# A change to a kernel

A Trainium2 kernel in raw Bass. Each change is traced through the code before it is run; then its result is given, and at the end why.

## The inputs

From the reference program:

~~~python
kernel_name = 'mk_flamingo_gated_d4_seqx_r8_aca9c9'
~~~

The reference program's inputs, by name, type and shape:

~~~text
x: float32 [16, 128, 128]
ctx_768: float32 [16, 77, 96]
g_xattn: float32 [4]
g_ffn: float32 [4]
L0_xattn_wq: float32 [128, 128]
L0_xattn_bq: float32 [128]
L0_xattn_wk: float32 [96, 128]
L0_xattn_bk: float32 [128]
L0_xattn_wv: float32 [96, 128]
L0_xattn_bv: float32 [128]
L0_xattn_wo: float32 [128, 128]
L0_xattn_bo: float32 [128]
L0_ffn_uzman_embeddings: float32 [8, 128]
L0_ffn_W1: float32 [8, 128, 512]
L0_ffn_b1: float32 [8, 512]
L0_ffn_W2: float32 [8, 512, 128]
L0_ffn_b2: float32 [8, 128]
L0_ffn_onbellek_durumu: float32 [8]
L1_xattn_Wq: float32 [128, 1024]
L1_xattn_Wk: float32 [96, 1024]
L1_xattn_Wv: float32 [96, 1024]
L1_xattn_Wo: float32 [1024, 128]
L1_xattn_bo: float32 [128]
L1_ffn_gate_w: float32 [128, 8]
L1_ffn_gate_b: float32 [8]
L1_ffn_expert_w: float32 [8, 128, 128]
L1_ffn_expert_b: float32 [8, 128]
L2_xattn_Wq: float32 [128, 128]
L2_xattn_bq: float32 [128]
L2_xattn_Wk: float32 [96, 128]
L2_xattn_bk: float32 [128]
L2_xattn_Wv: float32 [96, 128]
L2_xattn_bv: float32 [128]
L2_ffn_rms_w: float32 [128]
L2_ffn_gate_w: float32 [8, 128]
L2_ffn_W1: float32 [8, 128, 512]
L2_ffn_b1: float32 [8, 512]
L2_ffn_W2: float32 [8, 512, 128]
L2_ffn_b2: float32 [8, 128]
L3_xattn_Wq: float32 [128, 128]
L3_xattn_bq: float32 [128]
L3_xattn_Wk: float32 [96, 128]
L3_xattn_bk: float32 [128]
L3_xattn_Wv: float32 [96, 128]
L3_xattn_bv: float32 [128]
L3_xattn_Wo: float32 [128, 128]
L3_xattn_bo: float32 [128]
L3_ffn_W_fc: float32 [512, 128]
L3_ffn_ln_w: float32 [512]
L3_ffn_ln_b: float32 [512]
L3_ffn_W_proj: float32 [128, 512]
~~~

## The kernel

This version passes the check below. Parts that the changes do not touch are left out, as marked.

~~~python
from contextlib import ExitStack
import concourse.bass as bass
import numpy as np
from concourse import mybir
F32 = mybir.dt.float32
F32R = mybir.dt.float32r
ALU = mybir.AluOpType
ACT = mybir.ActivationFunctionType
AX = mybir.AxisListType
P = 128
B = 16
D = 128
SK = 77
SP = 78
DC = 96
GB = 4
NG = B // GB
GT = GB * P
# ... lines 19 to 24 left out
E = 8
HID = 512
NC_HID = HID // P
WCH = 2048
# ... lines 29 to 33 left out
C_NB = C_NA + 33
C_UP = C_NB + 33
# ... lines 36 to 65 left out
def build(nc, a, out):
    ctx = ExitStack()
    with ctx:
        def sem(name):
            return ctx.enter_context(nc.semaphore(name))
        def sems(prefix, *names):
            return type(prefix, (), {n: sem(f"{prefix}_{n}") for n in names})
        ps = ctx.enter_context(nc.psum_tensor("banks", [P, 8, 512], F32))
        top = [(nc.sbuf_base + 63) // 64 * 64]
        def place(name, shape, dt=F32, at=None):
            size = int(np.prod(shape[1:])) * 4
            offset = top[0] if at is None else at[0]
            t = nc.alloc_sbuf_tensor_at(name, shape, dt, offset=offset)
            size = (size + 63) // 64 * 64
            if at is None:
                top[0] += size
            else:
                at[0] += size
                at[1] = max(at[1], at[0])
            return t
# ... lines 86 to 88 left out
        xhi = place("xhi", [P, GT], F32R)
        xlo = place("xlo", [P, GT], F32R)
# ... lines 91 to 101 left out
        ones2 = place("ones2", [64, GT], F32R)
# ... lines 103 to 116 left out
        rraw = place("rraw", [P, 16])
# ... lines 118 to 120 left out
        rowb = place("rowb", [P, E])
        b2rep = place("b2rep", [GB * E, D])
        b2m_at = [top[0], top[0]]
        b2m = place("b2m", [GB * E, GB, D])
        b1 = place("b1", [P, E * NC_HID])
        rmsw = place("rmsw", [P, 1])
        cw = place("cw", [P, GB, E])
        cT = place("cT", [GB * E, P])
        cwT = [nc.alloc_sbuf_tensor_at("cwT_hi", [E, GT], F32R, offset=b2m_at[0]), place("cwT_lo", [E, GT], F32R)]
        sel = place("sel", [E, E], F32R)
# ... lines 131 to 137 stand in the diff
        lregion = [top[0], lend]
        v8 = place("v8", [P, GB * H * P + P], F32, lregion)
        top[0] = lregion[1]
        wregion = [top[0], top[0]]
        wb = [place("wb_hi", [P, 8, WCH // 2], F32R, wregion), place("wb_lo", [P, 8, WCH // 2], F32R, wregion)]
        wend = wregion[1]
        wregion = [top[0], wend]
        wo1 = place("wo1", [P, C1, D], F32, wregion)
        q1 = place("q1", [P, C1, GT], F32, wregion)
# ... lines 147 to 149 left out
        wregion = [top[0], wend]
# ... lines 151 to 157 left out
        top[0] = wend
        rden = place("rden", [P, H])
        s0 = top[0]
# ... lines 161 to 176 left out
        q2 = [place("q2_hi", [P, GT], F32R, s), place("q2_lo", [P, GT], F32R, s)]
# ... lines 178 to 183 left out
        acc = place("acc", [P, GT], F32, s)
        yw = [place("yw0", [P, GT], F32, s), place("yw1", [P, GT], F32, s)]
# ... lines 186 to 190 left out
        hgT = place("hgT", [P, 2, 4, P], F32, s)
        assert s[1] <= nc.sbuf_usable_end, (s[1], nc.sbuf_usable_end)
        print("SBUF used", s[1], "of", nc.sbuf_usable_end)
        ld = sems("loaded", "const", "x", "xrest", "ctx", "gate", "a", "r", "raw0", "raw1", "l1raw", "l1", "b", "l3")
        su = sems("setup", "braw", "zero", "dve", "tanh", "pe", "scratch", "plink", "vlink")
# ... lines 196 to 202 stand in the diff
        h1 = sems("head128", "w", "ctx", "qmm", "qhi", "q", "kmm", "khi", "k", "vmm", "v", "s", "max", "t", "nT",
                  "st", "exp", "o", "x", "big", "link")
        mx = sems("mixed", "w", "r", "d", "e", "c", "ct_mm", "ct", "b_mm", "xb", "o", "half", "x", "link")
        tn = sems("ternary", "sum", "gamma", "w", "wT_mm", "wT", "h", "act", "var", "rstd", "norm", "t_mm", "t",
                  "y", "x", "link")
        wr = sems("split", "big", "l1")
# ... lines 209 to 212 left out
        def f32(ap):
            return ap.bitcast(F32)
# ... lines 215 to 222 left out
        class Link:
            def __init__(self, eng, s_, per, step=0):
                self.eng, self.sem, self.per, self.step, self.n = eng, s_, per, step, 0
            def mark(self, ins):
                self.n += 1
                ins.then_inc(self.sem, 1)
            def wait(self, back=0):
                assert self.n > back
                self.eng.wait_ge(self.sem, self.step * self.per + self.n - back)
            def link(self, ins):
                self.mark(ins)
                self.wait()
            def end(self):
                assert self.n == self.per, (self.n, self.per)
        N_A = 9
        @block.sync
        def _(sp):
# ... lines 240 to 251 left out
            def load_experts(layer, i):
# ... lines 253 to 256 left out
                sp.dma_start(raw[i % 2][:, :].rearrange("p (e h) -> p e h", e=n), src)\
                  .then_inc((ld.raw0, ld.raw1)[i % 2], 16)
# ... lines 259 to 265 left out
            sp.dma_start(tg[:, 0, :], row(a["g_xattn"]).to_broadcast([P, 4])).then_inc(ld.gate, 16)
            sp.dma_start(tg[:, 1, :], row(a["g_ffn"]).to_broadcast([P, 4])).then_inc(ld.gate, 16)
            sp.dma_start(emb[:, 0, :], a["L0_ffn_uzman_embeddings"]).then_inc(ld.r, 16)
            sp.dma_start(rowb[:, :], row(a["L0_ffn_onbellek_durumu"]).to_broadcast([P, E])).then_inc(ld.r, 16)
# ... lines 270 to 284 left out
            sp.dma_start(raw[0][:, :], a["L1_xattn_Wq"]).then_inc(ld.l1raw, 16)
            for i, n in enumerate(("L1_xattn_Wk", "L1_xattn_Wv")):
                sp.wait_ge(wr.l1, i + 1)
                sp.dma_start(raw[0][0:DC, :], a[n]).then_inc(ld.l1raw, 16)
# ... lines 289 to 294 left out
            sp.dma_start(rraw[:, 0:E], a["L1_ffn_gate_w"]).then_inc(ld.r, 16)
            sp.dma_start(rowb[:, :], row(a["L1_ffn_gate_b"]).to_broadcast([P, E])).then_inc(ld.r, 16)
# ... lines 297 to 330 left out
        def _(pool):
            def rsqrt_front(n):
                pool.wait_ge(fr.var, n + 1)
                pool.tensor_tensor(rstd[:, :], vv[:, :], const[:, C_HALF:C_HALF + GB], ALU.pow).then_inc(fr.rstd, 1)
            def split_chunk(src, rows, hi, lo, links, done_, count):
                pool.tensor_copy(hi, src).then_inc(su.plink, 1)
                pool.wait_ge(su.plink, links)
                pool.tensor_tensor(lo, src, f32(hi), ALU.subtract).then_inc(done_, 1)
            def keys(G, b):
                if b == 0:
                    pool.wait_ge(h8.lo, 8 * G + 8)
# ... lines 342 to 346 left out
            def normalise(hs, G, b):
                for half in range(2):
                    pool.wait_ge(hs.rden, 2 * (4 * G + b) + half + 1)
                    e_ = sh[b % 2][:, 2 * half:2 * half + 2, :, :].rearrange("p u h t -> p (u h) t")
                    r_ = rd[b % 2][:, 8 * half:8 * half + 8].unsqueeze(2).to_broadcast([P, 8, SK])
# ... lines 352 to 370 left out
            for g in range(NG):
                rsqrt_front(g + 1)
                keys(g, 0)
                for b in range(GB):
# ... lines 375 to 377 left out
                    if b < 2:
                        i = 2 * g + b
                        pool.wait_ge((ld.raw0, ld.raw1)[b], 16 * (g + 1))
                        split_chunk(raw[b][:, :], P, wb[0][:, i, :], wb[1][:, i, :], i + 1, wr.big, i + 1)
            pool.wait_ge(ff.w_ss, 1)
            pool.tensor_tensor(emb_s[:, 1:2], emb_s[:, 0:1], const[0:E, C_PLUS:C_PLUS + 1], ALU.pow).then_inc(ff.w_rt, 1)
            def lengths(n):
                pool.wait_ge(ff.nn, n + 1)
                pool.tensor_tensor(rs[:, 1, :], rs[:, 0, :], const[:, C_PLUS:C_PLUS + GB], ALU.pow).then_inc(ff.rn, 1)
            def gather(G, experts_):
                for e in experts_:
                    pool.wait_ge(ff.yw, 8 * G + e + 1)
                    if e > 1:
                        pool.wait_ge(ff.acc, 7 * G + e - 1)
                    pool.tensor_tensor(acc[:, :], acc[:, :], yw[e % 2][:, :], ALU.add).then_inc(ff.acc, 1)
            lengths(0)
            for g in range(NG):
# ... lines 395 to 405 stand in the diff
            with pool.Fori(0, NG) as g:
                rsqrt_front(g + 2 * NG + 1)
                for b in range(GB):
                    normalise(h64, g, b)
            with pool.Fori(0, NG) as g:
                rsqrt_front(g + 3 * NG + 1)
            wait_done(pool, "mx", 1)
            pool.memset(v2[:, :, D:D + 1], 1.0).then_inc(su.scratch, 1)
            values_scratch()
# ... lines 415 to 423 stand in the diff
                rsqrt_front(g + 6 * NG + 1)
                keys(g + NG, 0)
                for b in range(GB):
                    if b < GB - 1:
                        keys(g + NG, b + 1)
# ... lines 429 to 434 left out
        def _(act):
            def copy(o_, i_, **kw):
                return act.activation(o_, i_, ACT.Copy, **kw)
            def front(n):
                act.wait_ge(fr.xt, n + 1)
                copy(xhi[:, :], ps[:, 7, :]).then_inc(fr.hi, 1)
            def attend(hs, G, scale, outputs):
# ... lines 442 to 446 left out
                for i in range(GB + 2):
# ... lines 448 to 451 left out
                    if 1 <= i <= GB:
                        for u in range(4):
                            act.wait_ge(hs.t, 4 * (4 * G + i - 1) + u + 1)
                            copy(prob[0:SK, u, :], ps[0:SK, 2 + u, :]).then_inc(hs.pT, 1)
                    if i < GB:
                        exps(i, (2, 3))
            def heads8(run, phase):
                def prepare(g):
                    G = g + NG * run
                    for u in range(8):
                        act.wait_ge(h8.mm, 8 * G + u + 1)
                        bank = ps[:, u % 6, :]
                        if u < 4:
                            copy(q[:, u, :, :].rearrange("p b t -> p (b t)"), bank,
                                 scale=const[:, C_CQ:C_CQ + 1]).then_inc(h8.hi, 1)
                        else:
                            copy(k[:, u - 4, :, :].rearrange("p b t -> p (b t)"), bank[:, 0:GB * SP],
                                 scale=const[:, C_CK:C_CK + 1]).then_inc(h8.hi, 1)
                    front(g + NG * phase + 1)
                    act.wait_ge(h8.v_mm, G + 1)
                    for b in range(GB):
                        blocks = v8[:, b * H * P:b * H * P + H * (P + D8)].rearrange("p (h w) -> p h w", w=P + D8)
                        ins = copy(blocks[0:SK, :, 0:D8],
                                   ps[0:SK, 6, b * P:b * P + P].rearrange("p (h d) -> p h d", h=H))
                    ins.then_inc(h8.v, 1)
                def outputs(G, b):
                    act.wait_ge(h8.o, 4 * G + b + 1)
                    copy(oT8[:, :], ps[:, 6, 0:P]).then_inc(h8.oT, 1)
                prepare(0)
                with act.Fori(0, NG - 1) as g:
                    attend(h8, g + NG * run, D8 ** -0.5, outputs)
                    prepare(g + 1)
                attend(h8, NG - 1 + NG * run, D8 ** -0.5, outputs)
            def experts(run, phase, func):
                def tanh(n):
# ... lines 487 to 492 stand in the diff
                        act.wait_ge(ff.o, 8 * G + e + 1)
                        if e >= 3:
                            act.wait_ge(ff.acc, 7 * G + e - 2)
                        act.activation(yw[e % 2][:, :] if e else acc[:, :], ps[:, 4 + e % 2, :], ACT.Identity,
                                       bias=b2T[:, e:e + 1]).then_inc(ff.y, 1)
                    for u in range(E * NC_HID):
# ... lines 499 to 515 stand in the diff
                        act.wait_ge(h64.qmm, 8 * g + c + 1)
                        copy(q1[:, c, :], ps[:, c % 4, :]).then_inc(h64.q, 1)
                    for i in range(2 * GB):
                        act.wait_ge(h64.vmm, 8 * g + i + 1)
                        copy(v1[0:SK, i // 2, 8 * (i % 2):8 * (i % 2) + 8, :].rearrange("p h d -> p (h d)"),
                             ps[0:SK, i % 4, :]).then_inc(h64.v, 1)
                    front(g + 2 * NG + 1)
                def outputs(g, b):
                    for half in range(2):
                        act.wait_ge(h64.o, 2 * (4 * g + b) + half + 1)
                        copy(oT[:, 4 * half:4 * half + 4, :].rearrange("p c t -> p (c t)"), ps[:, 6 + half, :])\
# ... lines 527 to 532 left out
            def mixed():
                with act.Fori(0, NG) as g:
                    act.wait_ge(mx.d, g + 1)
                    act.activation(rt[:, 3, :, :], rt[:, 2, :, :], ACT.Exp).then_inc(mx.e, 1)
                    front(g + 3 * NG + 1)
            def head128():
                with act.Fori(0, NG) as g:
                    act.wait_ge(h1.qmm, g + 1)
                    copy(q2[0][:, :], ps[:, 0, :]).then_inc(h1.qhi, 1)
                    act.wait_ge(h1.kmm, g + 1)
                    copy(k2[0][:, :, :].rearrange("p b t -> p (b t)"), ps[:, 1, 0:GB * SP]).then_inc(h1.khi, 1)
                    act.wait_ge(h1.vmm, g + 1)
                    copy(v2[:, :, 0:D], ps[0:SK, 2, :].rearrange("p (b d) -> p b d", b=GB)).then_inc(h1.v, 1)
                    front(g + 4 * NG + 1)
                    act.wait_ge(h1.st, g + 1)
                    act.activation(prob[0:SK, 0, :], ps[0:SK, 5, :], ACT.Exp).then_inc(h1.exp, 1)
            def ternary():
                with act.Fori(0, NG) as g:
# ... lines 551 to 553 left out
                    front(g + 7 * NG + 1)
# ... lines 555 to 560 left out
            act.wait_ge(ld.gate, 32)
            act.activation(tg[:, :, :], tg[:, :, :], ACT.Tanh).then_inc(su.tanh, 1)
# ... lines 563 to 583 left out
        def _(pe):
# ... lines 585 to 589 left out
            def front(n):
                pe.wait_ge(fr.xn, n + 1)
                for t in range(GB):
                    ins = pe.transpose(ps[:, 7, t * P:t * P + P], xn[:, t, :], idn)
                ins.then_inc(fr.xt, 1)
# ... lines 595 to 626 left out
            def heads8(run, phase):
# ... lines 628 to 630 left out
                def blocks(g):
                    G = g + NG * run
                    pe.wait_ge(fr.lo, g + NG * phase + 1)
                    pe.wait_ge(h8.ctx, G + 1)
                    for u in range(8):
                        if u >= 6:
                            pe.wait_ge(h8.lo, 8 * G + u - 5)
                        cols = slice(4 * (u % 4), 4 * (u % 4) + 4)
                        if u < 4:
                            o_ = ps[:, u % 6, :]
# ... lines 641 to 656 left out
                def scores(G, b, u):
                    if b == 0 and u == 0:
                        pe.wait_ge(h8.lo, 8 * G + 8)
# ... lines 660 to 684 left out
            def experts(run, phase):
# ... lines 686 to 688 left out
                else:
                    pe.wait_ge(ff.w_ss, 2)
                for j in range(1 if run else 2):
                    ins = pe.transpose(ps[:, 6, 8 * j:8 * j + E], emb[:, 2 * j, :], const[0:E, C_ID:C_ID + E])
                ins.then_inc(ff.w_mm, 1)
# ... lines 694 to 696 left out
                else:
                    pe.wait_ge(wr.big, 8)
                def logits(n_):
                    pe.wait_ge(fr.lo, n_ + 1)
                    n = E if run else 2 * E
# ... lines 702 to 707 stand in the diff
                    R = g + (NG + 1) * run
                    def up(e):
                        for c in range(NC_HID):
                            u = e * NC_HID + c
                            if u >= 4:
                                pe.wait_ge(ff.act, 32 * G + u - 3)
                            split3(ps[:, u % 4, :],
# ... lines 715 to 724 stand in the diff
                        o_ = ps[:, 4 + e % 2, :]
                        for c in range(NC_HID):
                            w_ = [z[:, 4 + e // 2, (4 * (e % 2) + c) * P:(4 * (e % 2) + c) * P + P] for z in wb]
                            pe.matmul(o_, w_[0], hhi[e % 2][:, c, :], start=(c == 0), stop=False)
                            pe.matmul(o_, w_[1], hhi[e % 2][:, c, :], start=False, stop=False)
# ... lines 730 to 749 stand in the diff
                        ins = pe.transpose(ps[:, 7, t * P:t * P + P], acc[:, t * P:t * P + P], idn)
                    ins.then_inc(ff.sum, 1)
            def heads64():
                wait_done(pe, "ff", 1)
                pe.wait_ge(ld.l1, 32)
                pe.wait_ge(wr.l1, 4)
                pe.wait_ge(su.scratch, 4)
                def blocks(g):
                    pe.wait_ge(fr.lo, g + 2 * NG + 1)
                    pe.wait_ge(h64.ctx, g + 1)
                    ct = tuple(c_[0:DC, :, :].rearrange("p b t -> p (b t)") for c_ in (chi, clo))
                    for c in range(C1):
# ... lines 762 to 766 left out
                        split3(ps[:, 4 + c % 2, 0:GB * SP], tuple(w_[0:DC, 1, c * P:c * P + P] for w_ in l1w), ct)\
# ... lines 768 to 775 left out
                def scores(g, b, u):
                    if b == 0 and u == 0:
                        pe.wait_ge(h64.k, 8 * g + 8)
                        pe.wait_ge(h64.v, 8 * g + 8)
                        pe.wait_ge(fr.lo, g + 2 * NG + 2)
# ... lines 781 to 808 left out
            def mixed():
                wait_done(pe, "h64", 1)
                pe.wait_ge(mx.w, 1)
                with pe.Fori(0, NG) as g:
                    pe.wait_ge(fr.lo, g + 3 * NG + 1)
# ... lines 814 to 823 left out
                    pe.transpose(ps[0:GB * E, 6, 0:P], cw[:, :, :].rearrange("p t e -> p (t e)"), idn)\
                        .then_inc(mx.ct_mm, 1)
                    half_(0)
                    pe.wait_ge(mx.ct, g + 1)
# ... lines 828 to 831 left out
            def head128():
# ... lines 833 to 835 left out
                with pe.Fori(0, NG) as g:
                    pe.wait_ge(fr.lo, g + 4 * NG + 1)
# ... lines 838 to 857 left out
                    for b in range(GB):
                        o_ = ps[0:SK, 5, b * P:b * P + P]
# ... lines 860 to 870 left out
            def ternary():
# ... lines 872 to 881 left out
                with pe.Fori(0, NG) as g:
                    pe.wait_ge(fr.lo, g + 7 * NG + 1)
                    for t in range(GB):
                        w_ = wf[:, :, :].rearrange("p c h -> p (c h)")
                        pe.matmul(ps[:, t, :], xhi[:, t * P:t * P + P], w_, start=True, stop=False)
                        pe.matmul(ps[:, t, :], xlo[:, t * P:t * P + P], w_, start=False, stop=True).then_inc(tn.h, 1)
# ... lines 888 to 916 left out
        def _(dve):
            def over(ap, n=E):
                return ap.unsqueeze(2).to_broadcast([P, GB, n])
            def along(col, n=E):
                return const[:, col:col + n].unsqueeze(1).to_broadcast([P, GB, n])
# ... lines 922 to 935 left out
            def front_a(gn, n):
                lk = Link(dve, fr.link, 11, n)
                for t in range(GB):
                    lk.mark(dve.bn_stats(st[:, t, :], x[:, bass.ds(gn * GB + t, 1), :].rearrange("p o d -> p (o d)")))
                variance(lk, st, D, mv[:, :, 0], mv[:, :, 1])
                dve.tensor_scalar(vv[:, :], mv[:, :, 1], const[:, bass.ds(n + C_NA, 1)], const[:, bass.ds(n + C_NB, 1)],
                                  ALU.mult, ALU.add).then_inc(fr.var, 1)
                lk.end()
            def front_b(gn, n):
                dve.wait_ge(fr.rstd, n + 1)
# ... lines 946 to 948 left out
                ins.then_inc(fr.xn, 1)
            def front_c(n):
                dve.wait_ge(fr.hi, n + 1)
                dve.tensor_tensor(xlo[:, :], ps[:, 7, :], f32(xhi[:, :]), ALU.subtract).then_inc(fr.lo, 1)
            def stage(lk, g, rows, s_):
# ... lines 954 to 956 left out
                dve.tensor_tensor(clo[0:rows, :, :], c_, f32(chi[0:rows, :, :]), ALU.subtract).then_inc(s_, 1)
            sl = Link(dve, su.vlink, 0)
            def add_to_x(tile_, w, in_, scalar, s_):
                xt = x[:, bass.ds(tile_, w), :].rearrange("p o d -> p (o d)")
                dve.scalar_tensor_tensor(out=xt, in0=in_, scalar=scalar, in1=xt, op0=ALU.mult, op1=ALU.add).then_inc(s_, 1)
            def attend(hs, G, add, prepare=None):
                for i in range(GB + 2):
                    if i < GB:
                        n = 4 * (4 * G + i)
                        for pair in range(2):
# ... lines 967 to 971 left out
                            for u in (2 * pair, 2 * pair + 1):
                                s_ = ps[:, u % 2, 0:4 * SP].rearrange("p (h t) -> p h t", h=4)[:, :, 0:SK]
                                dve.wait_ge(hs.max, n + u + 1)
                                dve.tensor_tensor(sh[i % 2][:, u, :, :], s_,
                                                  top_s[:, 4 * u:4 * u + 4].unsqueeze(2).to_broadcast([P, 4, SK]),
                                                  ALU.subtract).then_inc(hs.sub, 1)
# ... lines 978 to 991 left out
            def heads8_weights(run):
# ... lines 993 to 1004 left out
                dve.tensor_tensor(wq[1][:, :, 0:3, :], rep(a_raw[:, 0, :], P), f32(wq[0][:, :, 0:3, :]), ALU.subtract)
                dve.tensor_tensor(wk[1][0:K1, :, 0:3, :], rep(a_raw[:, 1, :], K1), f32(wk[0][0:K1, :, 0:3, :]),
                                  ALU.subtract)
                dve.tensor_tensor(wv[1][0:K1, :], a_raw[0:K1, 2, :], f32(wv[0][0:K1, :]), ALU.subtract)
                dve.tensor_tensor(bq2[32:64, :, 0:3, :], rep(a_bq[:, :], 64)[32:64], f32(bq2[32:64, :, 0:3, :]),
                                  ALU.subtract).then_inc(h8.w, 1)
            def heads8(run, phase):
                layer = 3 * run
                heads8_weights(run)
                def blocks(g):
                    G = g + NG * run
                    n = g + NG * phase + 1
                    gn = next_group(g)
                    lk = Link(dve, h8.link, 1, G)
                    stage(lk, g, DC + 1, h8.ctx)
                    lk.end()
                    front_a(gn, n)
                    for u in range(8):
                        dve.wait_ge(h8.hi, 8 * G + u + 1)
                        t_, m, w = (q, C_MQ, GT) if u < 4 else (k, C_MK, GB * SP)
                        t_ = t_[:, u % 4, :, :].rearrange("p b t -> p (b t)")
                        dve.scalar_tensor_tensor(out=t_, in0=ps[:, u % 6, 0:w], scalar=const[:, m:m + 1], in1=f32(t_),
                                                 op0=ALU.mult, op1=ALU.add).then_inc(h8.lo, 1)
                        if u == 3:
                            front_b(gn, n)
                def add(G, b):
# ... lines 1031 to 1033 left out
                front_c(NG * phase + 1)
                with dve.Fori(0, NG - 1) as g:
                    attend(h8, g + NG * run, add, lambda: blocks(g + 1))
                    front_c(g + NG * phase + 2)
                attend(h8, NG - 1 + NG * run, add)
            def second_biases(s_):
                dve.tensor_tensor(b2m[:, :, :], b2rep[:, :].unsqueeze(1).to_broadcast([GB * E, GB, D]),
                                  const[0:GB * E, C_TM:C_TM + GB].unsqueeze(2).to_broadcast([GB * E, GB, D]),
                                  ALU.mult).then_inc(s_, 1)
            def split_small(hi, lo, src):
                sl.link(dve.tensor_copy(hi, src))
                return dve.tensor_tensor(lo, src, f32(hi), ALU.subtract)
            def first_best(lk, s_, best, hit, tie, one):
                lk.link(dve.tensor_reduce(best, s_, AX.X, ALU.max))
                lk.link(dve.tensor_tensor(hit, s_, over(best), ALU.is_equal))
# ... lines 1049 to 1077 stand in the diff
                dve.wait_ge(ff.tanh, n + 1)
                lk.mark(dve.tensor_scalar(S[2], S[9], 0.5, 0.5, ALU.mult, ALU.add))
                lk.link(dve.tensor_scalar(S[3], S[9], -0.5, 0.5, ALU.mult, ALU.add))
                lk.mark(dve.tensor_tensor(R[7], R[9], over(S[3]), ALU.mult))
# ... lines 1082 to 1096 stand in the diff
                dve.wait_ge(ff.tanh, n + 1)
                lk.mark(dve.tensor_scalar(R[6], R[3], 1.0, None, ALU.add))
                lk.link(dve.tensor_scalar(R[7], R[3], -1.0, 1.0, ALU.mult, ALU.add))
                lk.link(dve.reciprocal(R[8], R[7]))
                lk.link(dve.tensor_tensor(R[9], R[6], R[8], ALU.mult))
                lk.link(dve.tensor_reduce(S[2], R[9], AX.X, ALU.add))
                lk.link(dve.reciprocal(S[3], S[2]))
                lk.link(dve.tensor_tensor(R[10], R[5], over(S[3]), ALU.mult))
                dve.tensor_scalar(cw[:, :, :], R[10], gate, None, ALU.mult).then_inc(ff.c, 1)
            def experts(run, phase):
                layer = 2 * run
                gate = tg[:, 1, layer:layer + 1]
                dve.wait_ge(ld.r, 16 * (13 if run else 4))
                n_ = E if run else 2 * E
                if not run:
                    sl.link(dve.tensor_tensor(emb[:, 1, :], emb[:, 0, :], emb[:, 0, :], ALU.mult))
                    dve.tensor_reduce(emb_s[:, 0:1], emb[:, 1, :], AX.X, ALU.add).then_inc(ff.w_ss, 1)
                    dve.wait_ge(ff.w_rt, 1)
                    sl.link(dve.tensor_scalar(emb_s[:, 2:3], emb_s[:, 1:2], 1e-8, None, ALU.add))
                    sl.link(dve.reciprocal(emb_s[:, 3:4], emb_s[:, 2:3]))
                    dve.tensor_scalar(emb[:, 2, :], emb[:, 0, :], emb_s[:, 3:4], None, ALU.mult).then_inc(ff.w_ss, 1)
                    sl.link(dve.tensor_scalar(rowb[:, :], rowb[:, :], 0.1, None, ALU.mult))
                dve.wait_ge(ff.w_mm, run + 1)
                if run:
                    sl.link(dve.tensor_scalar(rraw[:, 0:n_], ps[:, 6, 0:n_], rmsw[:, 0:1], None, ALU.mult))
                else:
                    sl.link(dve.tensor_copy(rraw[:, 0:n_], ps[:, 6, 0:n_]))
                split_small(rwt[0][:, 0:n_], rwt[1][:, 0:n_], rraw[:, 0:n_])
                sl.wait()
                dve.tensor_copy(sel[:, :], const[0:E, C_ID:C_ID + E])\
                   .then_inc(ff.w, 1)
                def squares(n):
                    if not run:
                        dve.tensor_tensor(rs[:, 2, :], mv[:, :, 1], rstd[:, :], ALU.mult).then_inc(ff.sq, 1)
# ... lines 1131 to 1145 stand in the diff
                    n = g + NG * phase + 1
                    gn = next_group(g)
                    R = g + (NG + 1) * run
                    def split(e):
                        if e >= 2:
                            dve.wait_ge(ff.o, 8 * G + e - 1)
                        for c in range(NC_HID):
                            u = NC_HID * e + c
                            dve.wait_ge(ff.act, 32 * G + u + 1)
                            dve.tensor_tensor(hlo[e % 2][:, c, :], hf[:, u % 4, :], f32(hhi[e % 2][:, c, :]),
                                              ALU.subtract).then_inc(ff.split, 1)
# ... lines 1157 to 1189 stand in the diff
                xt = x[:, bass.ds(g * GB, GB), :].rearrange("p t d -> p (t d)")
                dve.tensor_tensor(xt, xt, ps[:, 6, :], ALU.add).then_inc(s_, 1)
            def heads64():
                def blocks(g):
                    n = g + 2 * NG + 1
                    gn = next_group(g)
                    lk = Link(dve, h64.link, 1, g)
                    stage(lk, g, DC, h64.ctx)
                    lk.end()
                    front_a(gn, n)
                    for c in range(C1):
# ... lines 1201 to 1203 left out
                        if c == 1:
                            front_b(gn, n)
                def add(g, b):
# ... lines 1207 to 1209 left out
                front_c(2 * NG + 1)
                with dve.Fori(0, NG - 1) as g:
                    attend(h64, g, add, lambda: blocks(g + 1))
                    front_c(g + 2 * NG + 2)
                attend(h64, NG - 1, add)
            def mixed():
                dve.wait_ge(ld.r, 16 * 10)
                split_small(rwt[0][:, 0:E], rwt[1][:, 0:E], rraw[:, 0:E])
                second_biases(mx.w)
                R = [rt[:, i, :, :] for i in range(12)]
                S = [rs[:, i, :] for i in range(12)]
                with dve.Fori(0, NG) as g:
                    n = g + 3 * NG + 1
                    gn = next_group(g)
                    lk = Link(dve, mx.link, 36, g)
                    front_a(gn, n)
                    dve.wait_ge(mx.r, g + 1)
                    o_ = ps[:, 6, 0:GB * 16].rearrange("p (t e) -> p t e", e=16)[:, :, 0:E]
                    lk.link(dve.tensor_tensor(R[0], o_, rowb[:, :].unsqueeze(1).to_broadcast([P, GB, E]), ALU.add))
                    lk.link(dve.tensor_reduce(S[0], R[0], AX.X, ALU.max))
                    dve.tensor_tensor(R[2], R[0], over(S[0]), ALU.subtract).then_inc(mx.d, 1)
                    front_b(gn, n)
                    dve.wait_ge(mx.e, g + 1)
                    lk.link(dve.tensor_reduce(S[1], R[3], AX.X, ALU.add))
# ... lines 1234 to 1243 left out
                    dve.wait_ge(mx.ct_mm, g + 1)
                    dve.tensor_copy(cT[:, :], ps[0:GB * E, 6, 0:P]).then_inc(mx.ct, 1)
                    add_rows(g, mx.b_mm, g, mx.xb)
                    for i in range(2):
                        for e in range(4):
                            for t in range(GB):
# ... lines 1250 to 1257 left out
                                xt = x[:, bass.ds(g * GB + t, 1), :].rearrange("p o d -> p (o d)")
                                ins = dve.scalar_tensor_tensor(out=xt, in0=ps[:, t, e * P:e * P + P],
# ... lines 1260 to 1267 left out
            def head128():
# ... lines 1269 to 1277 left out
                dve.tensor_tensor(b_bq2[32:64, :], b_bq[32:64, :], f32(b_bq2[32:64, :]), ALU.subtract).then_inc(h1.w, 1)
                sl.wait()
                with dve.Fori(0, NG) as g:
                    n = g + 4 * NG + 1
                    gn = next_group(g)
# ... lines 1283 to 1286 left out
                    dve.tensor_tensor(q2[1][:, :], ps[:, 0, :], f32(q2[0][:, :]), ALU.subtract).then_inc(h1.q, 1)
                    dve.wait_ge(h1.khi, g + 1)
                    dve.tensor_tensor(k2[1][:, :, :].rearrange("p b t -> p (b t)"), ps[:, 1, 0:GB * SP],
                                      f32(k2[0][:, :, :]).rearrange("p b t -> p (b t)"), ALU.subtract).then_inc(h1.k, 1)
                    front_b(gn, n)
                    dve.wait_ge(h1.s, g + 1)
                    dve.tensor_reduce(nm2[:, :].unsqueeze(2),
                                      ps[:, 3, 0:GB * SP].rearrange("p (b t) -> p b t", b=GB)[:, :, 0:SK],
                                      AX.X, ALU.max, negate=True).then_inc(h1.max, 1)
# ... lines 1296 to 1298 left out
                    for b in range(2):
                        i = g * 2 + b
                        hi, lo = (t_[:, bass.ds(i, 1), :].rearrange("p o n -> p (o n)") for t_ in wb)
                        dve.wait_ge((ld.raw0, ld.raw1)[b], 16 * (g + NG + 1))
                        lk.link(dve.tensor_scalar(raw[b][:, :], raw[b][:, :], scal[:, bass.ds(i, 1)], None, ALU.mult))
                        lk.link(dve.tensor_scalar(hi, raw[b][:, :], 1.0, None, ALU.mult))
                        dve.tensor_tensor(lo, raw[b][:, :], f32(hi), ALU.subtract).then_inc(h1.big, 1)
# ... lines 1306 to 1311 left out
                    for b in range(GB):
                        xt = x[:, bass.ds(g * GB + b, 1), :].rearrange("p o d -> p (o d)")
                        o_ = ps[:, (6, 0)[b // 2], (b % 2) * (D + 1):(b % 2) * (D + 1) + D]
                        ins = dve.scalar_tensor_tensor(out=xt, in0=o_, scalar=rden[:, 4 + b:5 + b], in1=xt,
# ... lines 1316 to 1318 left out
            def ternary():
# ... lines 1320 to 1328 left out
                for j, w_ in enumerate((wfr, wpr)):
                    wv_ = w_[:, :, :].rearrange("p c d -> p (c d)")
                    sl.link(dve.tensor_scalar(hg[:, j, :], wv_, ta[:, 14 + j:15 + j], None, ALU.is_lt))
                    ins = dve.scalar_tensor_tensor(out=wv_, in0=wv_, scalar=ta[:, 12 + j:13 + j], in1=hg[:, j, :],
# ... lines 1333 to 1338 left out
                with dve.Fori(0, NG) as g:
                    n = g + 7 * NG + 1
                    gn = next_group(g)
# ... lines 1342 to 1348 left out
                    dve.tensor_scalar(ta[:, 0:4], mh[:, 1, :], 1e-5, None, ALU.add).then_inc(tn.var, 1)
                    dve.wait_ge(tn.rstd, g + 1)
                    for t in range(GB):
                        dve.tensor_scalar(hg[:, t, :], hg[:, t, :], mh[:, 0, t:t + 1], ta[:, 4 + t:5 + t],
                                          ALU.subtract, ALU.mult).then_inc(tn.norm, 1)
# ... lines 1354 to 1363 left out
            for i in range(4):
                o_ = ps[0:DC, i, 0:GB * SP].rearrange("p (b t) -> p b t", b=GB)[:, :, 0:SK]
                dve.tensor_copy(ctxT[0:DC, GB * i:GB * i + GB, 0:SK], o_).then_inc(su.dve, 1)
# ... lines 1367 to 1369 left out
            dve.wait_ge(su.tanh, 1)
# ... lines 1371 to 1401 left out
~~~

## The check

Each version is built for the chip and then run in the instruction-level simulator with its race detector on. The run must end, and the outputs must be finite and agree with the reference within bounds. A version can fail by a data race, a semaphore race, a deadlock, NaN or inf, wrong values, a read of memory that it has not written, or a refusal by the build. The simulator fills memory that was never written with NaN and refuses most reads of bytes that still belong to an earlier tile. The race detector takes semaphore waits and drains, with what follows from them, as order. Queue order serves between TensorE's matmuls and transposes, except in the row-tile case below; on another engine it does not order a compute instruction's write after an earlier compute instruction's read, whatever the distance. It also counts as data races, when nothing orders them, two engines on one PSUM bank and 32-partition quadrant, reads included; two matmuls from different row tiles of one tiling mode into one bank and quadrant; and two Pool instructions in which different Q7 cores both read or both write the same 16 partitions, the cores being counted from each operand's start partition. A wait on an engine's compute instruction covers its earlier compute instructions. Most reads of SBUF or PSUM bytes last written under another tensor's name are refused, padding included.

## Change 1, to the kernel above

~~~diff
--- before.py
+++ after.py
@@ -131,7 +131,9 @@
         b2T = place("b2T", [P, E])
         rt = place("rt", [P, 12, GB, E])
         rs = place("rs", [P, 12, GB])
-        raw = [place("raw0", [P, WCH // 2]), place("raw1", [P, WCH // 2])]
+        raw = [place("raw0", [P, WCH // 2])]
+        xf = nc.alloc_sbuf_tensor_at("xf", [P, GT], F32, offset=top[0])
+        raw.append(place("raw1", [P, WCH // 2]))
         lregion = [top[0], top[0]]
         l1w = [place("l1w_hi", [P, 4, INNER], F32R, lregion), place("l1w_lo", [P, 4, INNER], F32R, lregion)]
         lend = lregion[1]
@@ -196,7 +198,7 @@
         fr = sems("front", "link", "var", "rstd", "xn", "xt", "hi", "lo")
         h8 = sems("heads8", "w", "ctx", "mm", "hi", "lo", "v_mm", "v", "kbd", "s", "max", "sub", "exp", "den", "rden",
                   "prob", "t", "pT", "o", "oT", "y", "x", "link")
-        ff = sems("experts", "w_mm", "w_ss", "w_rt", "w", "r", "read", "read_hi", "sq", "nn", "rn", "d", "tanh", "c", "ct_mm", "ct",
+        ff = sems("experts", "w_mm", "w_ss", "w_rt", "w", "r", "read", "read_hi", "xf", "sq", "nn", "rn", "d", "tanh", "c", "ct_mm", "ct",
                   "h", "act", "split", "o", "y", "yw", "acc", "sum", "x", "link", "link1", "link2", "link3")
         h64 = sems("heads64", "ctx", "qmm", "kmm", "vmm", "q", "k", "v", "s", "max", "sub", "exp", "den", "rden",
                    "prob", "t", "pT", "o", "oT", "y", "x", "link")
@@ -395,11 +397,10 @@
                 rows = DC if g in (1, 2) else P
                 pool.wait_ge(ld.l1raw, 16 * (g + 1))
                 split_chunk(raw[0][0:rows, :], rows, l1w[0][0:rows, g, :], l1w[1][0:rows, g, :], 8 + g + 1, wr.l1, g + 1)
-                gather(g, (1, 2))
                 rsqrt_front(NG + g + 1)
-                gather(g, (3,))
+                gather(g, (1,))
                 lengths(g + 1)
-                gather(g, (4, 5, 6, 7))
+                gather(g, (2, 3, 4, 5, 6, 7))
             wait_done(pool, "ff", 1)
             prob_scratch()
             pool.memset(v1[:, :, :, :], 0.0).then_inc(su.scratch, 1)
@@ -415,9 +416,8 @@
             with pool.Fori(0, NG) as g:
                 rsqrt_front(g + 4 * NG + 1)
             with pool.Fori(0, NG) as g:
-                gather(g + NG, (1, 2))
                 rsqrt_front(g + 5 * NG + 1)
-                gather(g + NG, (3, 4, 5, 6, 7))
+                gather(g + NG, range(1, E))
             wait_done(pool, "ff", 2)
             prob_scratch()
             with pool.Fori(0, NG) as g:
@@ -487,6 +487,7 @@
                     act.wait_ge(ff.d, n + 1)
                     t_ = (rt[:, 3, :, :], rt[:, 2, :, :]) if run else (rs[:, 9, :], rs[:, 8, :])
                     act.activation(t_[0], t_[1], ACT.Tanh, scale=0.5).then_inc(ff.tanh, 1)
+                tanh(run * (NG + 1))
                 with act.Fori(0, NG) as g:
                     G = g + NG * run
                     def output(e):
@@ -499,17 +500,20 @@
                         e, c = u // NC_HID, u % NC_HID
                         if e >= 2 and c == 0:
                             output(e - 2)
-                        if e == 1 and c == 0:
-                            tanh(g + run * (NG + 1))
+                        if e == 6 and c == 0:
+                            act.wait_ge(fr.xt, g + NG * phase + 2)
+                            copy(xf[:, :], ps[:, 7, :]).then_inc(ff.xf, 1)
                         act.wait_ge(ff.h, 32 * G + u + 1)
                         act.activation(hhi[e % 2][:, c, :], ps[:, u % 4, :], func, bias=b1[:, u:u + 1])
                         if u >= 4:
                             act.wait_ge(ff.split, 32 * G + u - 3)
                         act.activation(hf[:, u % 4, :], ps[:, u % 4, :], func, bias=b1[:, u:u + 1])\
                            .then_inc(ff.act, 1)
-                    front(g + NG * phase + 1)
+                    act.wait_ge(ff.xf, G + 1)
+                    copy(xhi[:, :], xf[:, :]).then_inc(fr.hi, 1)
                     output(E - 2)
                     output(E - 1)
+                    tanh(g + run * (NG + 1) + 1)
             def heads64():
                 def prepare(g):
                     for c in range(C1):
@@ -702,6 +706,13 @@
                     for t in range(GB):
                         ins = split3(ps[:, 7, t * 16:t * 16 + n], tokens(xT, t), tuple(w_[:, 0:n] for w_ in rwt))
                     ins.then_inc(ff.r, 1)
+                def logits_ahead(G):
+                    pe.wait_ge(ff.xf, G + 1)
+                    n = E if run else 2 * E
+                    for t in range(GB):
+                        ins = pe.matmul(ps[:, 7, t * 16:t * 16 + n], xf[:, t * P:t * P + P], rraw[:, 0:n],
+                                        start=True, stop=True)
+                    ins.then_inc(ff.r, 1)
                 logits(NG * phase)
                 with pe.Fori(0, NG) as g:
                     G = g + NG * run
@@ -715,10 +726,12 @@
                                    tuple(w_[:, e // 2, (u % 8) * P:(u % 8) * P + P] for w_ in wb), xT)\
                                 .then_inc(ff.h, 1)
                     def down(e):
-                        if e:
+                        if e == E - 1:
+                            pe.wait_ge(ff.split, 32 * G + 4 * e + 4)
+                        elif e:
                             pe.wait_ge(ff.yw, 8 * G + e)
                         for j in range(2):
-                            pe.matmul(ps[:, 6, :], sel[:, e:e + 1].to_broadcast([E, P]), cwT[j][:, :], start=(j == 0), stop=(j == 1))
+                            pe.matmul(ps[:, 0 if e == E - 1 else 6, :], sel[:, e:e + 1].to_broadcast([E, P]), cwT[j][:, :], start=(j == 0), stop=(j == 1))
                         pe.wait_ge(ff.split, 32 * G + 4 * e + 4)
                         if e >= 2:
                             pe.wait_ge(ff.y, 8 * G + e - 1)
@@ -730,20 +743,21 @@
                             ins = pe.matmul(o_, w_[0], hlo[e % 2][:, c, :], start=False, stop=(c == NC_HID - 1))
                         ins.then_inc(ff.o, 1)
                     up(0)
-                    up(1)
-                    pe.wait_ge(ff.c, G + 1)
+                    pe.wait_ge(ff.c, R + 1)
                     for t in range(GB):
                         ins = pe.transpose(ps[0:E, 6, t * P:t * P + P], cw[:, t, :], idn)
                     ins.then_inc(ff.ct_mm, 1)
+                    up(1)
                     up(2)
                     pe.wait_ge(ff.ct, G + 1)
                     for e in range(E):
                         down(e)
                         if 1 <= e < E - 2:
                             up(e + 2)
-                        if e == E - 3:
+                        if e == 3:
                             front(g + NG * phase + 1)
-                    logits(g + NG * phase + 1)
+                        if e == 4:
+                            logits_ahead(G)
                     pe.wait_ge(ff.acc, 7 * G + 7)
                     pe.wait_ge(ff.read, R + 2)
                     for t in range(GB):
@@ -1049,29 +1063,34 @@
                 lk.link(dve.tensor_tensor(hit, hit, along(C_DOWN), ALU.mult))
                 lk.link(dve.tensor_reduce(tie, hit, AX.X, ALU.max))
                 lk.link(dve.tensor_tensor(one, hit, over(tie), ALU.is_equal))
-            def route_top2(lk, n):
+            def route_top2(lk, n, part):
                 R = [rt[:, i, :, :] for i in range(12)]
                 S = [rs[:, i, :] for i in range(12)]
-                dve.wait_ge(ff.r, n + 1)
-                o_ = ps[:, 7, 0:GB * 16].rearrange("p (t e) -> p t e", e=16)
-                dve.tensor_copy(R[2], o_[:, :, 0:E])
-                dve.tensor_copy(R[1], o_[:, :, E:2 * E]).then_inc(ff.read, 1)
-                dve.wait_ge(ff.rn, n + 1)
-                lk.link(dve.tensor_scalar(S[4], S[1], 1e-8, None, ALU.add))
-                lk.link(dve.reciprocal(S[5], S[4]))
-                dve.wait_ge(ff.read, n + 1)
-                lk.link(dve.tensor_tensor(R[0], R[1], over(S[5]), ALU.mult))
-                lk.mark(dve.tensor_tensor(R[1], R[0], rowb[:, :].unsqueeze(1).to_broadcast([P, GB, E]), ALU.add))
-                lk.link(dve.tensor_reduce(S[6], R[2], AX.X, ALU.min))
-                lk.link(dve.tensor_tensor(R[3], R[2], over(S[6]), ALU.is_equal))
-                lk.link(dve.tensor_tensor(R[4], R[3], along(C_UP), ALU.mult))
-                lk.link(dve.tensor_reduce(S[7], R[4], AX.X, ALU.max))
-                lk.link(dve.tensor_tensor(R[5], R[4], over(S[7]), ALU.is_equal))
-                lk.link(dve.scalar_tensor_tensor(out=R[6], in0=R[5], scalar=-1e30, in1=R[1], op0=ALU.mult, op1=ALU.add))
-                first_best(lk, R[6], S[10], R[7], S[11], R[9])
-                lk.link(dve.scalar_tensor_tensor(out=R[10], in0=R[9], scalar=-3e30, in1=R[6], op0=ALU.mult, op1=ALU.add))
-                first_best(lk, R[10], S[6], R[3], S[7], R[11])
-                dve.tensor_tensor(S[8], S[6], S[10], ALU.subtract).then_inc(ff.d, 1)
+                if part == 0:
+                    dve.wait_ge(ff.r, n + 1)
+                    o_ = ps[:, 7, 0:GB * 16].rearrange("p (t e) -> p t e", e=16)
+                    dve.tensor_copy(R[2], o_[:, :, 0:E])
+                    dve.tensor_copy(R[1], o_[:, :, E:2 * E]).then_inc(ff.read, 1)
+                    dve.wait_ge(ff.rn, n + 1)
+                    lk.link(dve.tensor_scalar(S[4], S[1], 1e-8, None, ALU.add))
+                    lk.link(dve.reciprocal(S[5], S[4]))
+                    dve.wait_ge(ff.read, n + 1)
+                    lk.link(dve.tensor_tensor(R[0], R[1], over(S[5]), ALU.mult))
+                    lk.mark(dve.tensor_tensor(R[1], R[0], rowb[:, :].unsqueeze(1).to_broadcast([P, GB, E]), ALU.add))
+                    lk.link(dve.tensor_reduce(S[6], R[2], AX.X, ALU.min))
+                    lk.link(dve.tensor_tensor(R[3], R[2], over(S[6]), ALU.is_equal))
+                    lk.link(dve.tensor_tensor(R[4], R[3], along(C_UP), ALU.mult))
+                    lk.link(dve.tensor_reduce(S[7], R[4], AX.X, ALU.max))
+                elif part == 1:
+                    lk.link(dve.tensor_tensor(R[5], R[4], over(S[7]), ALU.is_equal))
+                    lk.link(dve.scalar_tensor_tensor(out=R[6], in0=R[5], scalar=-1e30, in1=R[1], op0=ALU.mult,
+                                                     op1=ALU.add))
+                    first_best(lk, R[6], S[10], R[7], S[11], R[9])
+                else:
+                    lk.link(dve.scalar_tensor_tensor(out=R[10], in0=R[9], scalar=-3e30, in1=R[6], op0=ALU.mult,
+                                                     op1=ALU.add))
+                    first_best(lk, R[10], S[6], R[3], S[7], R[11])
+                    dve.tensor_tensor(S[8], S[6], S[10], ALU.subtract).then_inc(ff.d, 1)
             def weigh_top2(lk, n, gate):
                 R = [rt[:, i, :, :] for i in range(12)]
                 S = [rs[:, i, :] for i in range(12)]
@@ -1082,15 +1101,18 @@
                 lk.link(dve.tensor_tensor(R[8], R[11], over(S[2]), ALU.mult))
                 lk.link(dve.tensor_tensor(R[0], R[7], R[8], ALU.add))
                 dve.tensor_scalar(cw[:, :, :], R[0], gate, None, ALU.mult).then_inc(ff.c, 1)
-            def route_top1(lk, n):
+            def route_top1(lk, n, part):
                 R = [rt[:, i, :, :] for i in range(12)]
                 S = [rs[:, i, :] for i in range(12)]
-                dve.wait_ge(ff.r, n + 1)
-                o_ = ps[:, 7, 0:GB * 16].rearrange("p (t e) -> p t e", e=16)
-                dve.tensor_copy(R[0], o_[:, :, 0:E]).then_inc(ff.read, 1)
-                dve.wait_ge(ff.read, n + 1)
-                first_best(lk, R[0], S[0], R[1], S[1], R[5])
-                dve.tensor_tensor(R[2], R[0], over(S[0]), ALU.subtract).then_inc(ff.d, 1)
+                if part == 0:
+                    dve.wait_ge(ff.r, n + 1)
+                    o_ = ps[:, 7, 0:GB * 16].rearrange("p (t e) -> p t e", e=16)
+                    dve.tensor_copy(R[0], o_[:, :, 0:E]).then_inc(ff.read, 1)
+                elif part == 1:
+                    dve.wait_ge(ff.read, n + 1)
+                    first_best(lk, R[0], S[0], R[1], S[1], R[5])
+                else:
+                    dve.tensor_tensor(R[2], R[0], over(S[0]), ALU.subtract).then_inc(ff.d, 1)
             def weigh_top1(lk, n, gate):
                 R = [rt[:, i, :, :] for i in range(12)]
                 S = [rs[:, i, :] for i in range(12)]
@@ -1131,15 +1153,20 @@
                         dve.wait_ge(ff.sq, n + 1)
                         dve.scalar_tensor_tensor(out=rs[:, 0, :], in0=rs[:, 2, :], scalar=float(D), in1=rstd[:, :],
                                                  op0=ALU.mult, op1=ALU.mult).then_inc(ff.nn, 1)
-                def route(lk, n):
-                    (route_top1 if run else route_top2)(lk, n)
+                def route(lk, n, part):
+                    (route_top1 if run else route_top2)(lk, n, part)
                 weigh = weigh_top1 if run else weigh_top2
                 s_link = (ff.link, ff.link1)[run]
                 s_link2 = (ff.link2, ff.link3)[run]
                 PER, PER2 = ((21, 5), (5, 7))[run]
                 squares(0)
+                R0 = run * (NG + 1)
                 lk = Link(dve, s_link, PER, 0)
-                route(lk, run * (NG + 1))
+                for part in range(3):
+                    route(lk, R0, part)
+                lk.end()
+                lk = Link(dve, s_link2, PER2, 0)
+                weigh(lk, R0, gate)
                 lk.end()
                 with dve.Fori(0, NG) as g:
                     G = g + NG * run
@@ -1157,33 +1184,36 @@
                     def weighted(e):
                         dve.wait_ge(ff.y, 8 * G + e + 1)
                         y_ = yw[e % 2] if e else acc
-                        dve.tensor_tensor(y_[:, :], y_[:, :], ps[:, 6, :], ALU.mult).then_inc(ff.yw, 1)
+                        dve.tensor_tensor(y_[:, :], y_[:, :], ps[:, 0 if e == E - 1 else 6, :], ALU.mult).then_inc(ff.yw, 1)
                     split(0)
-                    lk = Link(dve, s_link2, PER2, g)
-                    weigh(lk, G, gate)
-                    lk.end()
                     dve.wait_ge(ff.ct_mm, G + 1)
                     dve.tensor_copy(cwT[0][:, :], ps[0:E, 6, :]).then_inc(ff.read_hi, 1)
-                    split(1)
                     dve.wait_ge(ff.read_hi, G + 1)
                     dve.tensor_tensor(cwT[1][:, :], ps[0:E, 6, :], f32(cwT[0][:, :]), ALU.subtract).then_inc(ff.ct, 1)
+                    split(1)
                     weighted(0)
+                    lk = Link(dve, s_link, PER, g + 1)
                     for e in range(2, E):
                         split(e)
+                        if e == 2:
+                            front_a(gn, n)
                         if e == 3:
-                            front_a(gn, n)
-                        if e == 5:
                             front_b(gn, n)
                             squares(g + 1)
                         if e == E - 1:
-                            front_c(n)
+                            dve.wait_ge(fr.hi, n + 1)
+                            dve.tensor_tensor(xlo[:, :], xf[:, :], f32(xhi[:, :]), ALU.subtract).then_inc(fr.lo, 1)
                         weighted(e - 1)
+                        if e >= E - 2:
+                            route(lk, R + 1, e - E + 2)
                     weighted(E - 1)
-                    lk = Link(dve, s_link, PER, g + 1)
-                    route(lk, R + 1)
+                    route(lk, R + 1, 2)
+                    lk.end()
                     dve.wait_ge(ff.sum, G + 1)
                     xt = x[:, bass.ds(g * GB, GB), :].rearrange("p t d -> p (t d)")
                     dve.tensor_tensor(xt, xt, ps[:, 7, :], ALU.add).then_inc(ff.x, 1)
+                    lk = Link(dve, s_link2, PER2, g + 1)
+                    weigh(lk, R + 1, gate)
                     lk.end()
             def add_rows(g, s_mm, G, s_):
                 dve.wait_ge(s_mm, G + 1)
~~~

### Trace

1. Hunks in order.
   - Placement: `xf` [P, GT] F32 (2048 B per partition) shares its start with `raw1` (4096 B).
   - Semaphores: `ff.xf` is added.
   - Pool, runs 0 and 1: `rsqrt_front` moves ahead of the gathers, and `lengths` follows `gather(g, (1,))`.
   - ACT: one `tanh` before the loop and one at each trip's end; at e = 6 bank 7 is copied to `xf`; `xhi` is made from `xf`.
   - PE: `logits_ahead` (xf × rraw into bank 7); expert 7's weight broadcast goes to bank 0; the `cw` transposes move before `up(1)` and wait on `ff.c` R+1; front moves to e = 3.
   - DVE: routes are cut into three parts; `weigh` runs before the loop and at the trip's end; front_a and front_b move, and `xlo` is made from `xf`.

2. Does `xf` collide with `raw1`? In run 0 the last printed Pool read of `raw1` ends with `wr.big` 8. PE's `pe.wait_ge(wr.big, 8)` precedes its `fr.xt`, on which ACT waits before writing `xf`. In `head128` each DVE read of `raw[b]` is linked, and DVE later issues `fr.xn`, which leads to `fr.xt`. Each name is written before it is read: ACT writes all of `xf`, and the DMA refills `raw1` before head128. The layer-2 load's own wait is in left-out lines. The printed SP code puts `l1raw` loads, then the L1 `rowb` reload, which must follow the last `rowb` read by run 0's routing. The layer-2 loads' position cannot be confirmed, but nothing printed puts one inside run 0.

3. Is `rraw` safe now that PE reads it on every trip? DVE writes it with a link before `ff.w`. The L1 reload of `rraw` stands directly before that of `rowb`, whose last reader is route index 4, itself after `ff.r` = 5. A guard sufficient for `rowb` covers the fourth `logits_ahead`. The operands are plain F32 SBUF tiles, 128 stationary columns and 16 or 8 moving ones, which is legal.

4. Counts for `ff.c`, `tanh`, `d`. Run 0 produces index 0 before the loop and 1..4 at the trip ends; run 1 produces 5..9. PE waits R+1: 1, 3, 4 for g = 0, 2, 3, and 6 for run 1's first trip, which is `weigh(lk, R0, gate)` with R0 = 5. ACT's `tanh(run*5)` and `tanh(g + run*5 + 1)` match. `s_link` is closed with 21 links for top2 (8 in part 0, 7 in part 1, 6 in part 2) and 5 for top1; `s_link2` with 5 and 7. All agree with PER and PER2, and steps 0, then g+1, give five uses.

5. Can the trip deadlock? Take G = 0.
   - DVE at e = 2 issues `front_a` before `weighted(1)`. Pool's `rsqrt_front` therefore gets `fr.var` without needing a gather, and DVE's `front_b` at e = 3 gets `rstd`.
   - `squares` then feeds `lengths`; `gather(1)` needs only `yw` 2, already given by DVE. Output(3) on ACT gets acc 1.
   - PE at e = 3 has issued `up(5)`, then front. ACT at e = 6 first needs `ff.o` 5, from `down(4)`, then `fr.xt`, both earlier on PE than `logits_ahead`. `up(6)`'s u = 27 needs act 24, which ACT emits before u = 24. ACT's `xf` copy then releases PE.
   - DVE part 0 follows `weighted(5)` and needs `ff.r` from e = 4 and `rn`: both available.
   - ACT's u = 31 needs split 28, from `split(6)`. Then `fr.hi` lets DVE make `xlo`.
   - `down(7)` needs split 32 and `ff.y` 6; output(7) gives y 8, DVE gives `yw` 8, part 2 gives `ff.d`, and ACT's final tanh proceeds. No cycle.

6. Does the earlier front let `xhi` or `xlo` be overwritten under `up(6)` and `up(7)`? ACT writes `xhi` only after the u loop, whose last wait is `ff.h` 32G+32, so every `up` is complete. DVE's `xlo` waits `fr.hi` behind that. This closes.

7. `logits_ahead` drops the `fr.lo` wait that `logits` had. Does the next trip's `up(0)` read unready `xlo`? PE waits `ff.acc` 7G+7; gather 7 waited for `yw` 8G+8, which DVE issues after the `xlo` instruction. A wait on DVE's later instruction covers `xlo`, and through `fr.hi` also `xhi`. After the last trip the next phase waits `fr.lo` in its printed blocks.

8. Bank 7. The order is front transposes, ACT copy, `ff.xf`, PE logits, `ff.r`, DVE copies, `ff.read` R+2, sum transposes, `ff.sum`, DVE add. With g = 0, R+2 = 2 is the second read, index 1. The next front waits `fr.xn`, later on DVE than the add. The Trainium skill states that different engines on one bank and quadrant collide even when both read; here no two are concurrent.

9. Bank 0 for expert 7. Its earlier content is u = 28, read twice by ACT. PE waits split 32G+32 before the broadcast, and each split follows `ff.act`, so ACT has left. DVE's `weighted(7)` reads bank 0 and `ff.y` 8 follows `ff.o` 8, after both matmuls. The next `up(0)` waits acc 7, hence `yw` 8. Bank 5's reuse keeps `ff.y` 8G+6. The K = 8 operands start at partition 0, as on bank 6, so no other row tile start appears.

10. Bank 6, `cwT` and `cw`. The next `cw` transposes follow acc 7, so `weighted(6)` is past. `cwT` is rewritten after `ct_mm`, a PE instruction later than every `down`; `down(0)` waits `ff.ct`. DVE rewrites `cw` after `ff.sum`, later on PE than its transposes.

11. Reuse of `rt`, `rs` and `xf`. Weigh's last read of R[0] is ordered by `ff.c`, PE, `ct_mm` before part 0 rewrites it. `squares` uses S[2] at e = 3, between weighs, and later link waits cover its read. ACT rewrites `xf` after the next `fr.xt`; PE's logits are earlier on PE, and the `xlo` and `xhi` reads reach PE by acc 7.

12. Values: the ahead logits use an unsplit fp32 product of the same weights, and the group index n = g+NG·phase+1 is unchanged in front_a, front_b, `fr.xt` (+2) and `fr.hi`. Nothing found changes a result. The riskiest access is `up(0)` reading `xlo` without `fr.lo`, closed by `pe.wait_ge(ff.acc, 7 * G + 7)`. The remaining doubt is the unprinted wait on layer-2 `raw1` loads. A pass is the forecast.

Verdict before the run: it passes the check (chance of passing: 80 in 100).

### Result

The version passed the check.

## Why change 1 passed

A near version deadlocked:

~~~text
DeadlockException: Deadlock detected!
simulate(): machine quiescent with 14 timeline(s) still parked — deadlock:
  Core 0: DVE waits for PL, PL waits for DVE.
  The program has branches, so an instruction said to be still to come may never run.
  Core 0: DVE is stuck at I-6215 (TensorScalarPtr, kernel.py:963): front_rstd (Sem123) is 5 and must be >= 6. PL I-421 (TensorTensor, kernel.py:336) would add 1, but comes 2 instructions after I-418, where PL is stuck; 9 more instructions would add to it.
  Core 0: PL is stuck at I-418 (EventSemaphore, just before kernel.py:394): experts_yw (Sem171) is 2 and must be >= 3. DVE I-6099 (TensorTensor, kernel.py:1189) adds 1 on each pass of its loop, a
~~~

From that version to this one:

~~~diff
--- before.py
+++ after.py
@@ -398,9 +398,8 @@
                 pool.wait_ge(ld.l1raw, 16 * (g + 1))
                 split_chunk(raw[0][0:rows, :], rows, l1w[0][0:rows, g, :], l1w[1][0:rows, g, :], 8 + g + 1, wr.l1, g + 1)
-                gather(g, (1, 2))
                 rsqrt_front(NG + g + 1)
-                gather(g, (3,))
+                gather(g, (1,))
                 lengths(g + 1)
-                gather(g, (4, 5, 6, 7))
+                gather(g, (2, 3, 4, 5, 6, 7))
             wait_done(pool, "ff", 1)
             prob_scratch()
@@ -418,7 +417,6 @@
                 rsqrt_front(g + 4 * NG + 1)
             with pool.Fori(0, NG) as g:
-                gather(g + NG, (1, 2))
                 rsqrt_front(g + 5 * NG + 1)
-                gather(g + NG, (3, 4, 5, 6, 7))
+                gather(g + NG, range(1, E))
             wait_done(pool, "ff", 2)
             prob_scratch()
~~~

The easiest place to break is Pool's queue against DVE's. In a trip DVE runs `split(2)`, `front_a`, `weighted(1)`, then at e = 3 `split(3)` and `front_b`, and only then `weighted(2)`. `front_b` begins with `dve.wait_ge(fr.rstd, n + 1)`. So Pool must supply that `rstd` before it asks for the `ff.yw` increment of `weighted(2)`.

In this version `rsqrt_front(NG + g + 1)` stands before every gather. It needs only `fr.var`, which `front_a` gives. `gather(g, (1,))` then needs `ff.yw` 8g+2, already given at e = 2. `lengths` needs `ff.nn`, which `squares` feeds just before `weighted(2)`.

The near version has `gather(g, (1, 2))` first. Its message shows the cycle on the first trip of run 0. Pool waits for `experts_yw` 3 with 2 present, which is expert 2's gather. DVE waits for `front_rstd` 6 with 5 present, which is `front_b` with n = 5. Pool's adding instruction lies 2 instructions behind its own stuck wait. The second loop's `gather(g + NG, (1, 2))` has the same order; that loop was not reached.

The deciding rule comes from the code and the message: each engine meets its waits in order, so a wait may not stand ahead of an instruction that the waited-for engine itself needs before it can give the awaited increment.

On a chip. No chip run of this version is shown, and a pass in the simulator leaves that open.

The trace in hindsight. The forecast was right. Step 5 decided it: it saw that `rsqrt_front` gets `fr.var` "without needing a gather" and that `gather(1)` needs only `yw` 2, which is the order the near version lacks. No step that the forecast rests on is found false. Two details are loose and change nothing: in step 2 the last `head128` read of `raw[b]`, the subtraction into `lo`, is not linked but increments `h1.big`, and the later `fr.xn` still orders it; in step 6 the u loop's last wait is `ff.split` 32G+28, which follows the `ff.h` 32G+32 wait. The recounts hold: 8 + 7 + 6 = 21 links for top2, 5 for top1, and 5 and 7 for the weighing.

Steps 2 and 3 rested on left-out lines: the wait before the layer-2 `raw1` load, and the one before the L1 reload of `rraw`. The pass settles both for the simulator's check.

To carry over. When one engine's step is moved earlier in a loop, list what the engine that feeds it must issue first, and check that none of those waits needs an increment that comes after the moved step.
